# A change to a kernel

A Trainium2 kernel in raw Bass. Each change is traced through the code before it is run; then its result is given, and at the end why.

## The inputs

From the reference program:

~~~python
kernel_name = 'mk_seq_postln_d2_jaxref_r8_7d7fbb'
~~~

The reference program's inputs, by name, type and shape:

~~~text
L0_attn_x: float32 [4, 512, 256]
L0_attn_q_kernel: float32 [256, 256]
L0_attn_k_kernel: float32 [256, 64]
L0_attn_v_kernel: float32 [256, 64]
L0_attn_out_kernel: float32 [256, 256]
L0_ffn_router_w: float32 [8, 256]
L0_ffn_gate_up_proj: float32 [8, 256, 1024]
L0_ffn_down_proj: float32 [8, 512, 256]
L0_ffn_shared_gate_w: float32 [256, 512]
L0_ffn_shared_up_w: float32 [256, 512]
L0_ffn_shared_down_w: float32 [512, 256]
L1_attn_W_qkv: float32 [768, 256]
L1_attn_b_qkv: float32 [768]
L1_attn_W_out: float32 [256, 256]
L1_attn_b_out: float32 [256]
L1_ffn_w_up_q: int32 [1024, 256]
L1_ffn_w_up_scale: float32 [1024, 4]
L1_ffn_b_up: float32 [1024]
L1_ffn_w_up_lora_a: float32 [256, 16]
L1_ffn_w_up_lora_b: float32 [16, 1024]
L1_ffn_w_down_q: int32 [256, 1024]
L1_ffn_w_down_scale: float32 [256, 16]
L1_ffn_b_down: float32 [256]
L1_ffn_w_down_lora_a: float32 [1024, 16]
L1_ffn_w_down_lora_b: float32 [16, 256]
~~~

## The kernel

This version passes the check below. Parts that the changes do not touch are left out, as marked.

~~~python
from contextlib import ExitStack
import numpy as np
import concourse.bass as bass
from concourse import mybir
F32 = mybir.dt.float32
BF16 = mybir.dt.bfloat16
I32 = mybir.dt.int32
U32 = mybir.dt.uint32
ALU = mybir.AluOpType
ACT = mybir.ActivationFunctionType
AX = mybir.AxisListType
P = 128
B = 4
S = 512
C = 256
NC_ = C // P
NT = S // P
TT = B * NT
NH = 16
HD = C // NH
KV0 = 4
QK0 = C + KV0 * HD
QKV0 = C + 2 * KV0 * HD
E = 8
FE = 512
NF = FE // P
MT = TT + E - 1
HID = 1024
NK = HID // P
RANK = 16
BLOCK = 64
HG = NH // 4
Q_PARTS = (0, 0, 0, 1, 1, 2)
K_PARTS = (0, 1, 2, 0, 1, 0)
STACK = 6 * HD
LN_EPS = 1e-5
RMS_EPS = 1e-6
NEG = -1e30
MAXES = [(qt, h, 4 // (qt + 1) if qt < 2 else 1) for qt in range(NT)
         for h in range(0, NH, 4 // (qt + 1) if qt < 2 else 1)]
A_FILL = [
    "-F0 -F1 +X0 +X1", "-G0 -F2 -F3 +Q0", "-G1 -P0", "-P1 +Q1", "+Q2", "+Q3", "-N0 -N1", "-R0 -Sg0", "-Su0",
    "-Sg1 -Su1", "-Sg2", "+T0 +T1 +T2 -Su2", "-Sg3", "-Su3", "-D0", "-D1",
]
C_FILL = [
    "-cF0 -cF1 =cO0 +cL0", "-cG0 -cF2 -cF3 +cX0", "-cG1 -cP0 +cL1 +cX1", "-cP1 +cQ0 =cO1", "+cQ1 +cQ2", "+cQ3 +cV0 +cV1",
    "-cN0 -cN1 -cH0 -cH1", "-cH2 -cH3 +m -cH4 +m +m", "-cH5 +m +m +m -cH6 +m +m", "+m -cH7 +m +m +m +m",
    "+m +m -cD0 +m +m +m +m +m", "+m +m -cD1 +m +m +m +m +m +m", "+m +m +m -cD2 +m +m +m +m", "+m +m +m +m +m +m +m +m +m", "+cM0", "-cD3",
]
C_END = "-cF0 -cF1 -cG0 -cF2 -cF3 -cG1 -cP0 =cO0 -cP1 =cO1 -cN0 -cN1 " \
    "-cH0 -cH1 -cH2 -cH3 -cH4 -cH5 -cH6 -cH7 -cD0 -cD1 -cO0 -cD2 -cD3 -cO1"
C_START = """Wb0 Wat0 Wat1 Wat2 cL0 cL1 cX0 cX1 cQ0 cQ1 cQ2 cQ3 cV0 cV1 Wu0 Wul0 Wu1 Wul1 Wu2 Wul2 Wu3 Wul3
m m m m Wd0 m m Wdl0 m m m m Wd1 m m Wdl1 m m m m m Wd2 m m m m Wdl2 m m m m m Wd3 m m m m Wdl3 m m m m m m m m m m m m m m
cM0"""
A_END = "ID0 Wq0 Wq1 Wq2 Wo0"
DVE_ONLY = ("cL", "cO")
def expand(names, batch, m):
    steps = []
    for x in names.split():
        sign = x[0] if x[0] in "+-=" else ""
        x = x.lstrip("+-=")
        b = batch[sign]
        if x == "m":
            if 0 <= b < B:
                steps.append(("max", b, m[0]))
            m[0] += 1
        elif 0 <= b < B:
            steps.append((x[:-1], b, int(x[-1])))
    return steps
def attention_order(fill, name, ahead):
    steps = []
    last = B * len(fill) - 1
    for b in range(B):
        m = [0]
        for i, names in enumerate(fill):
            k = b * len(fill) + i
            if k == 0 or not ahead:
                steps.append((name + "S", b, i))
            if ahead and k < last:
                steps.append((name + "S", (k + 1) // len(fill), (k + 1) % len(fill)))
            steps += expand(names, {"-": b - 1, "+": b + 1, "=": b - 2}, m)
            steps.append((name + "P", b, i))
        assert m[0] in (0, len(MAXES))
    return steps
def ends(fill, sign, b):
    return expand(" ".join(x for names in fill for x in names.split() if x[0] == sign), {sign: b}, [0])
def a_order():
    last = ends(A_FILL, "-", B - 1)
    at = last.index(("R", B - 1, 0)) + 1
    return ([("rw", 0, 0)] + ends(A_FILL, "+", 0) + attention_order(A_FILL, "att", False) + last[:at] + [("RK", 0, 0)]
            + last[at:] + expand(A_END, {"": 0}, [0]))
def c_order():
    return (expand(C_START, {"": 0}, [0]) + attention_order(C_FILL, "catt", True)
            + expand(C_END, {"-": B - 1, "=": B - 2}, [0]))
def post_ln_layers(nc, ins, out):
    a_steps, c_steps = a_order(), c_order()
    shared = [s for s in a_steps + c_steps if "att" not in s[0] and s[0] not in DVE_ONLY]
    unit_no = {s: n for n, s in enumerate(shared)}
    with ExitStack() as ctx:
        words = (nc.sbuf_bytes_remaining() if callable(nc.sbuf_bytes_remaining) else nc.sbuf_bytes_remaining) // 32 * 8 - 8
        arena = ctx.enter_context(nc.sbuf_tensor("arena", [P, words], F32))
        ps = ctx.enter_context(nc.psum_tensor("ps", [P, 8, 512], F32))
        top = [0]
        def place(shape, dt=F32):
            n = int(np.prod(shape)) * (2 if dt == BF16 else 4)
            n = (n + 31) // 32 * 8
            at = top[0]
            top[0] += n
            assert top[0] <= words, (top[0] * 4, words * 4)
            ap = arena[:, at:at + n]
            if dt != F32:
                ap = ap.bitcast(dt)
            ap = ap[:, 0:int(np.prod(shape))]
            if len(shape) > 1:
                names = "abcd"[:len(shape)]
                ap = ap.rearrange(f"p ({' '.join(names)}) -> p {' '.join(names)}",
                                  **{x: s for x, s in zip(names[1:], shape[1:])})
            return ap
        ident = place([P])
        identb = place([P], BF16)
        upper = place([P])
        ones = place([P])
        negmask = place([P], BF16)
        cosb = place([NT, HD])
        sinb = place([NT, HD])
        iotae = place([E])
        iotaj = place([24])
        tok_id = place([TT])
        x_sb = place([TT, C])
        slot_i = place([TT], I32)
# ... lines 131 to 135 left out
        top[0] = dn_at
        q_stack = place([2, NH, S], BF16)
        assert top[0] <= after_dn
        top[0] = after_dn
        zone = top[0]
# ... lines 141 to 143 left out
        rot = place([NT, QK0])
        o_sb = place([HG, S])
        attn = place([2, C])
        zone_end = top[0]
# ... lines 148 to 168 left out
        mv = place([NT, 2])
        rden = place([NH])
        logits = place([NT, E])
        top8 = place([NT, 8])
# ... lines 173 to 198 left out
        yg = place([2, C])
        assert top[0] <= zone_end, (top[0], zone_end)
        top[0] = zone_end
        w1_qkv = place([NC_, 3 * C])
# ... lines 203 to 220 left out
        raw_end = top[0]
        assert top[0] <= small_at, (top[0], small_at)
        n_b = onehot.rearrange("p t e -> p (t e)")
        top[0] = gu_at
        cq_stack = place([2, NH, S], BF16)
        ck_stack = place([2, NH, S], BF16)
        assert top[0] <= dn_at
        top[0] = dn_at
        cv_aug = place([2, NT, NH, 2 * HD])
        hid_t = place([NK, S])
        assert top[0] <= after_dn
        top[0] = zone
        bv_b = place([C])
# ... lines 234 to 239 left out
        y2 = place([NT, C])
        mneg = place([NT, NH])
        mparts = place([NT, 2, NH], BF16)
        m_t = place([S], BF16)
        cattn = place([2, C])
        cresid = place([S])
        assert top[0] <= zone_end, (top[0], zone_end)
        top[0] = raw_at
        cparts = place([2, 3, S], BF16)
        qf = [place([S])]
        cprobs = place([2, 4, S])
# ... lines 251 to 256 left out
        scr = nc.dram_tensor("parts_dram", [2 * B, 3, 2 * C, S], BF16).ap()
        xs_dram = nc.dram_tensor("xs_dram", [TT * P, C], F32).ap()
        id_dram = nc.dram_tensor("id_dram", [MT * P, 1], F32).ap()
        yg_dram = nc.dram_tensor("yg_dram", [MT * P, C], F32).ap()
        def sem(name):
            return ctx.enter_context(nc.semaphore(name))
# ... lines 263 to 285 left out
        pv_done = sem("pv_done")
# ... lines 287 to 313 left out
        s_nat = sem("layer1_raw_loaded")
        s_bias = sem("layer1_bias_loaded")
        deq = sem("dequantised")
        bqk_ready = sem("qk_bias_ready")
        gathered = sem("rows_gathered")
        x2_ready = sem("x2_ready")
        qf_ready = sem("qk_biased")
        cparts_ready = sem("cparts_ready")
        cs_scr = [sem(f"cparts_in_dram{i}") for i in range(2)]
        cs_stack = [sem(f"cstacks_loaded{i}") for i in range(2)]
        mx_full = [sem(f"max_scores_full{i}") for i in range(2)]
        mx_done = [sem(f"max_done{i}") for i in range(2)]
        m_parts = sem("max_parts_ready")
        s_m = sem("max_rows_loaded")
        kones = sem("k_ones_ready")
        x3_ready = sem("x3_ready")
        y_ready = sem("y_ready")
        s_out = sem("out_stored")
        def bank(step):
            return ps[:, 6 + unit_no[step] % 2, :]
        def take(pe, step):
            u = unit_no[step]
            if u >= 2:
                pe.wait_ge(unit_free[u % 2], u // 2)
            return ps[:, 6 + u % 2, :]
        def filled(eng, step):
            u = unit_no[step]
            eng.wait_ge(unit_full[u % 2], u // 2 + 1)
            return ps[:, 6 + u % 2, :]
        def consumed(eng, step):
            u = unit_no[step]
            eng.wait_ge(unit_free[u % 2], u // 2 + 1)
        def full_of(step):
            return unit_full[unit_no[step] % 2]
        def free_of(step):
            return unit_free[unit_no[step] % 2]
        block = ctx.enter_context(nc.Block())
        head0, headc = NT * HG, NT * HG
        @block.sync
        def _(sp):
# ... lines 354 to 368 left out
            sp.dma_start(s_down, ins["shared_down_w"].rearrange("(c p) n -> p c n", p=P)).then_inc(s_w1, 16)
            def stacks(step, qs, ks, nk, s_done):
                for j in range(6):
                    rows = slice(HD * j, HD * (j + 1))
                    sp.dma_start(qs[rows, :, :], scr[step, Q_PARTS[j], 0:C, :].rearrange("(h d) n -> d h n", d=HD))\
                      .then_inc(s_done, 16)
                    sp.dma_start(ks[rows, 0:nk, :],
                                 scr[step, K_PARTS[j], C:C + nk * HD, :].rearrange("(h d) n -> d h n", d=HD))\
                      .then_inc(s_done, 16)
            def layer0_stacks(b):
                for i in range(3):
                    w = P if i < 2 else KV0 * HD
                    sp.wait_ge(parts_ready, 3 * b + i + 1)
                    sp.dma_start(scr[b, :, P * i:P * i + w, :].rearrange("r p n -> p r n"), parts[0:w, i % 2, :, :])\
                      .then_inc(s_scr[i % 2], 16)
                sp.wait_ge(s_scr[0], 32 * (b + 1))
                sp.wait_ge(s_scr[1], 16 * (b + 1))
                if b >= 2:
                    sp.wait_ge(pv_done, head0 * (b - 1))
                stacks(b, q_stack[:, b % 2], k_stack[:, b % 2], KV0, s_stack[b % 2])
            def gate_up_load(experts):
                for e in experts:
                    sp.dma_start(gu[:, e, :, :], ins["gate_up_proj"][e].rearrange("(c p) n -> p c n", p=P))\
                      .then_inc(s_gu, 16)
            def xs_store(b):
                sp.wait_ge(xs_ready, b + 1)
                sp.dma_start(xs_dram[S * b:S * (b + 1), :].rearrange("(t p) c -> p t c", p=P), xs).then_inc(s_xs, 16)
# ... lines 396 to 404 left out
            xs_store(1)
            layer0_stacks(3)
            xs_store(2)
            sp.wait_ge(pv_done, head0 * B)
            for e in range(E):
                sp.dma_start(dn[:, e, :, :], ins["down_proj"][e].rearrange("(f p) n -> p f n", p=P)).then_inc(s_dn, 16)
            xs_store(3)
            sp.wait_ge(s_scat, 16 * TT)
            sp.dma_start(id_row[0:MT, :], id_dram.rearrange("(j p) a -> j (p a)", p=P)).then_inc(s_idr, 16)
            consumed(sp, ("D", B - 1, 0))
            consumed(sp, ("D", B - 1, 1))
            sp.dma_start(n_qkv, ins["W_qkv"].rearrange("(r p) n -> p r n", p=P)).then_inc(s_proj, 16)
            sp.dma_start(n_o, ins["W_out"].rearrange("(r p) n -> p r n", p=P)).then_inc(s_proj, 16)
            for dst, src in ((n_up.bitcast(I32), ins["w_up_q"].rearrange("(r p) n -> p r n", p=P)),
                             (n_ups, ins["w_up_scale"].rearrange("(r p) n -> p r n", p=P)),
                             (n_dn.bitcast(I32), ins["w_down_q"].rearrange("(r p) n -> p r n", p=P)),
                             (n_dns, ins["w_down_scale"].rearrange("(r p) n -> p r n", p=P)),
                             (n_ua, ins["w_up_lora_a"].rearrange("(r p) n -> p r n", p=P)),
                             (n_ub[0:RANK], ins["w_up_lora_b"]),
                             (n_da, ins["w_down_lora_a"].rearrange("(r p) n -> p r n", p=P)),
                             (n_db[0:RANK], ins["w_down_lora_b"]),
                             (n_b[0:4], ins["b_qkv"][0:2 * C].rearrange("(r p) -> r p", p=P)),
                             (n_b[4:4 + NK], ins["b_up"].rearrange("(r p) -> r p", p=P))):
                sp.dma_start(dst, src).then_inc(s_nat, 16)
            def y_store(j, half):
                sp.wait_ge(y_sb, j + 1)
                sp.dma_start(yg_dram[bass.ds(j * P, P), :], yg[:, half, :]).then_inc(y_st[half], 16)
            y_store(0, 0)
            with sp.Fori(0, 10) as i:
                for d in (1, 2):
                    y_store(2 * i + d, d % 2)
            y_store(21, 1)
            y_store(22, 0)
            sp.wait_ge(y_full, MT)
            for dst, src in ((bv_b, ins["b_qkv"][2 * C:3 * C]), (bo_b, ins["b_out"]), (bd_b, ins["b_down"])):
                sp.dma_start(dst, src.rearrange("(a n) -> a n", a=1).to_broadcast([P, C])).then_inc(s_bias, 16)
            def out_store(b):
                for i in range(2):
                    sp.wait_ge(y_ready, 2 * b + i + 1)
                    sp.dma_start(out.rearrange("b (t p) c -> b p t c", p=P)[b][:, 2 * i:2 * i + 2, :],
                                 y2[:, 2 * i:2 * i + 2, :]).then_inc(s_out, 16)
            for b in range(B):
                for i in range(4):
                    sp.wait_ge(cparts_ready, 4 * b + i + 1)
                    sp.dma_start(scr[B + b, :, P * i:P * (i + 1), :].rearrange("r p n -> p r n"), cparts[:, i % 2, :, :])\
                      .then_inc(cs_scr[i % 2], 16)
                sp.wait_ge(cs_scr[0], 32 * (b + 1))
                sp.wait_ge(cs_scr[1], 32 * (b + 1))
                if b >= 2:
                    sp.wait_ge(pv_done, head0 * B + headc * (b - 1))
                stacks(B + b, cq_stack[:, b % 2], ck_stack[:, b % 2], NH, cs_stack[b % 2])
                consumed(sp, ("cM", b, 0))
                for j in range(2):
                    sp.dma_start(cq_stack[STACK + j:STACK + j + 1, b % 2, :, :], m_t[NH * j:NH * (j + 1), :])\
                      .then_inc(s_m, 16)
                if b >= 2:
                    out_store(b - 2)
            out_store(B - 2)
            out_store(B - 1)
            sp.wait_ge(s_out, 32 * B)
        @block.tensor
        def _(pe):
            def wide(step, pieces, inputs):
                dst = take(pe, step)
                for col, src, idn, rows in pieces:
                    n = src.shape[0]
                    last = nc.tensor.transpose(dst[0:rows, col:col + n], src, idn)
                last.then_inc(full_of(step), 1)
            def products(step, groups):
                dst = take(pe, step)
                for (rows, lo, hi), pairs in groups:
                    for n, (a, w) in enumerate(pairs):
                        last = nc.tensor.matmul(dst[0:rows, lo:hi], a, w, start=(n == 0), stop=(n == len(pairs) - 1))
                last.then_inc(full_of(step), 1)
            def cols(t):
                return slice(P * t, P * (t + 1))
            pe.wait_ge(s_const, 96)
            pe.wait_ge(s_ones, 2)
            for step in a_steps:
                n, b, i = step
                if n == "rw":
                    pe.wait_ge(s_w0, 96)
                    wide(step, [(E * c, silu_sb[0:E, cols(c)], ident[0:E, 0:E], P) for c in range(2)], None)
                elif n == "X":
                    pe.wait_ge(s_x[b], 16)
                    wide(step, [(P * (2 * t + c), x_sb[:, NT * b + 2 * i + t, cols(c)], ident, P)
                                for t in range(2) for c in range(2)], None)
                elif n == "Q":
                    consumed(pe, ("X", b, 0))
                    consumed(pe, ("X", b, 1))
                    products(step, [((P, 0, QKV0), [(x_t[:, c, cols(i)], w_qkv[:, c, :]) for c in range(2)])])
                elif n == "T":
                    pe.wait_ge(rope_done, b + 1)
                    w = P if i < 2 else KV0 * HD
                    wide(step, [(P * t, rot[:, t, P * i:P * i + w], ident, w) for t in range(NT)], None)
                elif n == "attS":
# ... lines 501 to 503 left out
                    for g in range(4):
                        last = nc.tensor.matmul(ps[:, g, :], k_stack[0:STACK, b % 2, hg, cols(kt)],
                                                q_stack[0:STACK, b % 2, 4 * hg + g, :], start=True, stop=True)
                        if g % 2:
                            last.then_inc(s_full[g // 2], 1)
                elif n == "attP":
                    k = head0 * b + i
                    hg, kt = i // NT, i % NT
                    if i == 0:
                        pe.wait_ge(v_ready, b + 1)
                    if kt == 0 and HG * b + hg >= 2:
                        pe.wait_ge(o_evac, HG * b + hg - 1)
                    for g in range(4):
                        if g % 2 == 0:
                            pe.wait_ge(exp_done[g // 2], k + 1)
                        last = nc.tensor.matmul(ps[32 * g:32 * g + 32, 4 + hg % 2, :], v_aug[:, kt, hg, :],
                                                probs[:, g, :], start=(kt == 0), stop=(kt == NT - 1))
                    last.then_inc(pv_done, 1)
                elif n == "F":
                    pe.wait_ge(o_evac, HG * (b + 1))
                    wide(step, [(P * hg, o_sb[:, hg, cols(i)], ident, P) for hg in range(HG)], None)
                elif n == "G":
                    consumed(pe, ("F", b, 2 * i))
# ... lines 527 to 542 left out
                elif n in ("Sg", "Su"):
                    pe.wait_ge(s_w1, 48)
                    w = s_gate if n == "Sg" else s_up
                    products(step, [((P, 0, S), [(w[:, c, cols(i)], x1_t[:, c, :]) for c in range(2)])])
                elif n == "D":
                    consumed(pe, ("Su", b, 2))
                    consumed(pe, ("Su", b, 3))
                    products(step, [((P, C * t, C * (t + 1)), [(h_t[:, f, cols(2 * i + t)], s_down[:, f, :])
                                                              for f in range(NF)]) for t in range(2)])
                elif n == "RK":
                    consumed(pe, ("R", B - 1, 0))
                    pe.wait_ge(topped, 2 * B)
# ... lines 555 to 566 left out
            def xg_turn(j, half, n, i):
                pe.wait_ge(xg_in[half], 16 * (i + 1))
                if n:
                    pe.wait_ge(xgt_sb, j)
                for c in range(2):
                    last = nc.tensor.transpose(ps[:, 4, cols(c)], xg[:, half, cols(c)], ident)
                last.then_inc(xgt_ps, 1)
            def gate_or_up(j, half, n, up, e):
                if not up:
                    pe.wait_ge(xgt_sb, j + 1)
                    if n >= 2:
                        pe.wait_ge(h_done, j - 1)
                for c in range(2):
                    last = nc.tensor.matmul(ps[:, 2 * half + up, :], xg_t[:, half, c, :],
                                            gu[:, e, c, FE * up:FE * (up + 1)], start=(c == 0), stop=(c == 1))
                last.then_inc(u_full if up else g_full, 1)
            def h_turn(j, half, n):
                pe.wait_ge(h_done, j + 1)
                if n:
                    pe.wait_ge(ht_sb, j)
                for f in range(NF):
                    last = nc.tensor.transpose(ps[:, 5, cols(f)], hh[:, half, cols(f)], ident)
                last.then_inc(ht_ps, 1)
            def down(j, half, n, e):
                pe.wait_ge(ht_sb, j + 1)
                if n >= 2:
                    pe.wait_ge(y_sb, j - 1)
                for f in range(NF):
                    last = nc.tensor.matmul(ps[:, 6 + half, 0:C], hh_t[:, half, f, :], dn[:, e, f, :],
                                            start=(f == 0), stop=(f == NF - 1))
                last.then_inc(y_full, 1)
            def expert(j):
                return pe.value_load(ej_i[0:1, bass.ds(j, 1)], min_val=0, max_val=E - 1)
            pe.wait_ge(experts_ready, 1)
            pe.wait_ge(s_gu, 16 * E)
# ... lines 602 to 609 left out
            def tile_body(j, half, n, i, last=0):
                if last < 2:
                    e1 = expert(j + 1)
                    gate_or_up(j + 1, 1 - half, n + 1, 0, e1)
                h_turn(j, half, n)
                if last < 1:
                    xg_turn(j + 2, half, n + 2, i)
                if last < 2:
                    gate_or_up(j + 1, 1 - half, n + 1, 1, e1)
                down(j, half, n, expert(j))
# ... lines 620 to 627 left out
            for step in c_steps:
# ... lines 629 to 651 left out
                elif n in ("cX", "cN"):
                    pe.wait_ge(x2_ready if n == "cX" else x3_ready, 2 * b + i + 1)
                    wide(step, [(P * (2 * t + c), x_sb[:, NT * b + 2 * i + t, cols(c)], ident, P)
                                for t in range(2) for c in range(2)], None)
# ... lines 656 to 663 left out
                elif n == "max":
                    qt, h0, nh = MAXES[i]
                    if i == 0:
                        pe.wait_ge(cs_stack[b % 2], 192 * (b // 2 + 1))
                    dst = take(pe, step)
                    w = P * (qt + 1)
# ... lines 670 to 682 left out
                elif n == "cattS":
                    hg, kt = i // NT, i % NT
                    k = head0 * B + headc * b + i
                    if i == 0:
                        pe.wait_ge(s_m, 32 * (b + 1))
                        pe.wait_ge(kones, 1)
                    for g in range(4):
# ... lines 690 to 696 left out
                elif n == "cattP":
# ... lines 698 to 701 left out
                    if kt == 0:
                        pe.wait_ge(o_evac, HG * (B + b) + hg - 1)
                    pe.wait_ge(masked, headc * b + i + 1)
                    for g in range(4):
                        last = nc.tensor.matmul(ps[32 * g:32 * g + 32, 4 + hg % 2, P * kt:S],
                                                cv_aug[:, b % 2, kt, 4 * hg + g, :],
                                                cprobs[:, i % 2, g, P * kt:S], start=(kt == 0), stop=(kt == NT - 1))
                    last.then_inc(pv_done, 1)
                elif n == "cF":
                    pe.wait_ge(o_evac, HG * (B + b + 1))
                    wide(step, [(P * hg, co_sb[:, hg, cols(i)], ident, P) for hg in range(HG)], None)
                elif n == "cG":
# ... lines 714 to 731 left out
        def _(act):
            copy = ACT.Copy
            for step in a_steps:
# ... lines 735 to 742 left out
                elif n == "T":
                    if 3 * b + i >= 2:
                        act.wait_ge(s_scr[i % 2], 32 * b if i == 0 else 16 * b if i == 1 else 32 * b + 16)
                    src = filled(act, step)
                    w = P if i < 2 else KV0 * HD
                    nc.scalar.activation(parts[0:w, i % 2, 0, :], src[0:w, :], copy).then_inc(part1, 1)
                elif n == "attS":
                    for p in range(2):
                        act.wait_ge(s_full[p], head0 * b + i + 1)
                        nc.scalar.activation(probs[:, 2 * p:2 * p + 2, :], ps[:, 2 * p:2 * p + 2, :], ACT.Exp)\
                          .then_inc(exp_done[p], 1)
# ... lines 754 to 767 left out
            def silu_tile(j, half, n):
                act.wait_ge(g_full, j + 1)
                if n >= 2:
                    act.wait_ge(h_done, j - 1)
                nc.scalar.activation(sg[:, half, :], ps[:, 2 * half, :], ACT.Silu).then_inc(sg_ready, 1)
            def ht_tile(j, half, n):
                act.wait_ge(ht_ps, j + 1)
                if n >= 2:
                    act.wait_ge(y_full, j - 1)
                nc.scalar.activation(hh_t[:, half, :, :].rearrange("p f n -> p (f n)"), ps[:, 5, :], copy)\
                  .then_inc(ht_sb, 1)
# ... lines 779 to 789 left out
            for step in c_steps:
# ... lines 791 to 803 left out
                elif n == "cQ":
                    src = filled(act, step)
                    if 4 * b + i >= 2:
                        act.wait_ge(cparts_ready, 4 * b + i - 1)
                    consumed(act, ("Wb", 0, 0))
                    act.wait_ge(bqk_ready, 1)
                    nc.scalar.activation(qf[i % 2], src, ACT.Identity, bias=b_qk[:, i:i + 1],
                                         scale=0.25 if i < 2 else 1.0).then_inc(free_of(step), 1)
                elif n == "cattS":
                    kt = i % NT
                    if headc * b + i >= 2:
                        act.wait_ge(pv_done, head0 * B + headc * b + i - 1)
                    for p in range(2):
                        act.wait_ge(s_full[p], head0 * B + headc * b + i + 1)
                        nc.scalar.activation(cprobs[:, i % 2, 2 * p:2 * p + 2, P * kt:S], ps[:, 2 * p:2 * p + 2, P * kt:S],
                                             ACT.Exp).then_inc(exp_done[p], 1)
                elif n == "cM":
                    src = filled(act, step).bitcast(BF16)
                    if b:
                        act.wait_ge(s_m, 32 * b)
                    nc.scalar.activation(m_t[0:2 * NH, :], src[0:2 * NH, 0:S], copy).then_inc(free_of(step), 1)
                elif n == "cH":
                    nc.scalar.activation(hid_t[:, i, :], filled(act, step), ACT.Relu, bias=b_up[:, i:i + 1])\
                      .then_inc(free_of(step), 1)
        @block.vector
        def _(v):
            done = [0]
            def link(ins_):
                done[0] += 1
                ins_.then_inc(dve, 1)
                v.wait_ge(dve, done[0])
            def tick(ins_):
                done[0] += 1
                ins_.then_inc(dve, 1)
            def settle():
                v.wait_ge(dve, done[0])
            def rsqrt(x, y, t):
                link(nc.vector.tensor_scalar(t.bitcast(I32), x.bitcast(I32), 1, None, ALU.arith_shift_right))
                link(nc.vector.tensor_scalar(y.bitcast(I32), t.bitcast(I32), -1.0, float(0x5F3759DF), ALU.mult, ALU.add))
                for _ in range(3):
                    link(nc.vector.tensor_tensor(t, y, y, ALU.mult))
                    link(nc.vector.scalar_tensor_tensor(out=t, in0=t, scalar=-0.5, in1=x, op0=ALU.mult, op1=ALU.mult))
                    link(nc.vector.scalar_tensor_tensor(out=y, in0=t, scalar=1.5, in1=y, op0=ALU.add, op1=ALU.mult))
            def stats(b, i, rows):
                for t in range(2):
                    tick(nc.vector.bn_stats(st[:, 2 * i + t, :], rows[:, t, :]))
                settle()
                for t in range(2):
                    tick(nc.vector.bn_aggr(mv[:, 2 * i + t, :], st[:, 2 * i + t, :]))
                settle()
            def normalise(dst, src, i, done_sem, n):
                half = mv[:, 2 * i:2 * i + 2, :]
                link(nc.vector.tensor_scalar(rs_a[:, 0:2], half[:, :, 1], LN_EPS, None, ALU.add))
                rsqrt(rs_a[:, 0:2], rs[:, 0:2], rs_b[:, 0:2])
                tick(nc.vector.tensor_scalar(dst[:, 0, :], src[:, 0, :], half[:, 0, 0:1], rs[:, 0:1], ALU.subtract, ALU.mult))
                nc.vector.tensor_scalar(dst[:, 1, :], src[:, 1, :], half[:, 1, 0:1], rs[:, 1:2], ALU.subtract, ALU.mult)\
                  .then_inc(done_sem, 1)
                settle()
                v.wait_ge(done_sem, n)
            def heads(src, dst, r, step):
                wide = src.rearrange("p (h r) -> p h r", r=2 * HD)
                link(nc.vector.reciprocal(r, wide[:, :, HD]))
                nc.vector.tensor_tensor(dst.rearrange("p (h d) -> p h d", d=HD), wide[:, :, 0:HD],
                                        r.unsqueeze(2).to_broadcast([P, NH, HD]), ALU.mult).then_inc(free_of(step), 1)
            nc.vector.memset(ones, 1.0).then_inc(s_ones, 1)
            nc.vector.memset(v_aug, 1.0).then_inc(s_ones, 1)
# ... lines 870 to 874 left out
            for step in a_steps:
# ... lines 876 to 907 left out
                elif n == "attS" and i == 0:
                    if b:
                        v.wait_ge(pv_done, head0 * b)
                    nc.vector.tensor_copy(v_aug[:, :, :, 0:HD], qkv[:, :, QK0:QKV0].rearrange("p t (h d) -> p t h d", d=HD))\
                      .then_inc(v_ready, 1)
                elif n == "T":
                    w = P if i < 2 else KV0 * HD
                    src = bank(step)
                    v.wait_ge(part1, 3 * b + i + 1)
# ... lines 917 to 925 left out
                elif n == "attP" and i % NT == NT - 1:
                    hg = i // NT
                    v.wait_ge(pv_done, head0 * b + i + 1)
                    nc.vector.tensor_copy(o_sb[:, hg, :], ps[:, 4 + hg % 2, :]).then_inc(o_evac, 1)
                elif n == "F":
# ... lines 931 to 941 left out
                elif n == "R":
# ... lines 943 to 945 left out
                    for t in range(NT):
                        last = nc.vector.max(top8[:, t, :], logits[:, t, :])
                        if t < NT - 1:
                            tick(last)
# ... lines 950 to 970 left out
                elif n == "D":
# ... lines 972 to 974 left out
                    nc.vector.tensor_tensor(rows, src, rows, ALU.add).then_inc(free_of(step), 1)
                elif n == "RK":
                    src = filled(v, step)
                    flat = "p t e -> p (t e)"
# ... lines 979 to 1011 left out
                elif n in ("Wq", "Wo"):
                    dst = w1_qkv[:, :, 2 * P * i:2 * P * (i + 1)] if n == "Wq" else w1_o
                    src = filled(v, step).rearrange("p (r c n) -> p r c n", r=2, c=2)
                    nc.vector.tensor_copy(dst.rearrange("p c (r n) -> p r c n", r=2), src).then_inc(free_of(step), 1)
            def xgt_tile(j, half, n):
                v.wait_ge(xgt_ps, j + 1)
                if n >= 2:
                    v.wait_ge(u_full, j - 1)
                nc.vector.tensor_copy(xg_t[:, half, :, :].rearrange("p c n -> p (c n)"), ps[:, 4, 0:C]).then_inc(xgt_sb, 1)
            def h_tile(j, half, n):
                v.wait_ge(sg_ready, j + 1)
                v.wait_ge(u_full, j + 1)
                if n >= 2:
                    v.wait_ge(ht_ps, j - 1)
                nc.vector.tensor_tensor(hh[:, half, :], ps[:, 2 * half + 1, :], sg[:, half, :], ALU.mult).then_inc(h_done, 1)
            def y_tile(j, half, n, i):
                v.wait_ge(y_full, j + 1)
                if n >= 2:
                    v.wait_ge(y_st[half], 16 * i)
                nc.vector.tensor_copy(yg[:, half, :], ps[:, 6 + half, 0:C]).then_inc(y_sb, 1)
            xgt_tile(0, 0, 0)
            xgt_tile(1, 1, 1)
            h_tile(0, 0, 0)
            xgt_tile(2, 0, 2)
            h_tile(1, 1, 1)
            y_tile(0, 0, 0, 0)
            xgt_tile(3, 1, 2)
            h_tile(2, 0, 2)
            y_tile(1, 1, 1, 0)
            with v.Fori(0, 9) as i:
                for d in (2, 3):
                    xgt_tile(2 * i + (d + 2), d % 2, 2)
                    h_tile(2 * i + (d + 1), 1 - d % 2, 2)
                    y_tile(2 * i + d, d % 2, 2, i + 1)
            xgt_tile(22, 0, 2)
            h_tile(21, 1, 2)
            y_tile(20, 0, 2, 10)
            h_tile(22, 0, 2)
            y_tile(21, 1, 2, 10)
            y_tile(22, 0, 2, 11)
            v.wait_ge(s_bias, 48)
            for step in c_steps:
                n, b, i = step
                if n == "Wat":
                    dst = ua_t if i == 0 else da_t[:, 512 * (i - 1):512 * i]
                    w = C if i == 0 else 512
                    nc.vector.tensor_copy(dst[0:RANK, :], filled(v, step)[0:RANK, 0:w]).then_inc(free_of(step), 1)
                elif n == "Wb":
                    src = filled(v, step)
                    tick(nc.vector.tensor_copy(b_up, src[:, 4:4 + NK]))
                    nc.vector.tensor_copy(b_qk, src[:, 0:4]).then_inc(free_of(step), 1)
                    consumed(v, step)
                    nc.vector.tensor_scalar(b_qk[:, 0:2], b_qk[:, 0:2], 0.25, None, ALU.mult).then_inc(bqk_ready, 1)
                elif n == "Wul":
                    c, half = i // 2, i % 2
                    consumed(v, ("Wu", 0, i))
                    dst = w_up[:, c, 512 * half:512 * half + 512]
                    nc.vector.tensor_tensor(dst, filled(v, step), dst, ALU.add).then_inc(free_of(step), 1)
                elif n == "Wdl":
                    consumed(v, ("Wd", 0, i))
                    dst = w_dn[:, 2 * i:2 * i + 2, :].rearrange("p r n -> p (r n)")
                    nc.vector.tensor_tensor(dst, filled(v, step), dst, ALU.add).then_inc(free_of(step), 1)
                elif n == "cL":
                    rows = x_sb[:, NT * b + 2 * i:NT * b + 2 * i + 2, :]
                    v.wait_ge(gathered, 16 * NT * (b + 1))
                    link(nc.vector.tensor_tensor(rows, rows, yrow[:, 2 * i:2 * i + 2, :], ALU.add))
                    stats(b, i, rows)
                    normalise(rows, rows, i, x2_ready, 2 * b + i + 1)
                elif n == "cQ":
                    s = i % 2
                    consumed(v, step)
                    if 4 * b + i >= 2:
                        v.wait_ge(cs_scr[i % 2], 16 * ((4 * b + i) // 2))
                    link(nc.vector.tensor_copy(cparts[:, s, 0, :], qf[s]))
                    link(nc.vector.tensor_tensor(cresid, qf[s], cparts[:, s, 0, :], ALU.subtract))
                    link(nc.vector.tensor_copy(cparts[:, s, 1, :], cresid))
                    nc.vector.tensor_tensor(cparts[:, s, 2, :], cresid, cparts[:, s, 1, :], ALU.subtract)\
                      .then_inc(cparts_ready, 1)
                elif n == "cV":
                    if b == 0 and i == 0:
                        v.wait_ge(kones, 1)
                    if b >= 2:
                        v.wait_ge(pv_done, head0 * B + headc * (b - 1))
                    src = filled(v, step).rearrange("p (t h d) -> p t h d", t=2, d=HD)
                    for t in range(2):
                        last = nc.vector.tensor_tensor(cv_aug[:, b % 2, 2 * i + t, :, 0:HD], src[:, t, :, :],
                                                       bv_b.rearrange("p (h d) -> p h d", d=HD), ALU.add)
                        if t == 0:
                            tick(last)
                    last.then_inc(free_of(step), 1)
                elif n == "max":
                    qt, h0, nh = MAXES[i]
                    w = P * (qt + 1)
                    if i == 0 and b:
                        v.wait_ge(m_parts, b)
                    nc.vector.tensor_reduce(mneg[:, qt, h0:h0 + nh],
                                            filled(v, step)[:, 0:nh * w].rearrange("p (h n) -> p h n", n=w),
                                            AX.X, ALU.max, negate=True).then_inc(free_of(step), 1)
                elif n == "cM":
                    consumed(v, ("max", b, len(MAXES) - 2))
                    consumed(v, ("max", b, len(MAXES) - 1))
                    link(nc.vector.tensor_copy(mparts[:, :, 0, :], mneg))
                    nc.vector.tensor_tensor(mparts[:, :, 1, :], mneg, mparts[:, :, 0, :], ALU.subtract).then_inc(m_parts, 1)
                elif n == "cattP" and i % NT == NT - 1:
                    hg = i // NT
                    v.wait_ge(pv_done, head0 * B + headc * b + i + 1)
                    nc.vector.tensor_copy(co_sb[:, hg, :], ps[:, 4 + hg % 2, :]).then_inc(o_evac, 1)
                elif n == "cF":
                    src = filled(v, step)
                    if i:
                        consumed(v, ("cF", b, i - 1))
                    heads(src, cattn[:, i % 2, :], rden, step)
                elif n == "cP":
                    rows = x_sb[:, NT * b + 2 * i:NT * b + 2 * i + 2, :]
                    src = filled(v, step).rearrange("p (t n) -> p t n", t=2)
                    nc.vector.tensor_tensor(rows, src, rows, ALU.add).then_inc(free_of(step), 1)
                    consumed(v, step)
# ... lines 1129 to 1131 left out
                elif n == "cD":
# ... lines 1133 to 1135 left out
                    link(nc.vector.tensor_tensor(row, row, bd_b, ALU.add))
                elif n == "cO":
                    rows = x_sb[:, NT * b + 2 * i:NT * b + 2 * i + 2, :]
                    stats(b, i, rows)
# ... lines 1140 to 1143 left out
        def _(pool):
            pool.wait_ge(slots_ready, 1)
            pool.wait_ge(s_zero, 16)
            pool.wait_ge(s_w0, 96)
            for t in range(TT):
                nc.gpsimd.indirect_dma_start(out=id_dram, out_offset=bass.IndirectOffsetOnAxis(ap=slot_i[:, t:t + 1], axis=0),
                                             in_=tok_id[:, t:t + 1], in_offset=None).then_inc(s_scat, 16)
            consumed(pool, ("ID", 0, 0))
            pool.wait_ge(s_xs, 16 * B)
            for j in range(MT):
                if j >= 2:
                    pool.wait_ge(xgt_ps, j - 1)
                nc.gpsimd.indirect_dma_start(out=xg[:, j % 2, :], out_offset=None, in_=xs_dram,
                                             in_offset=bass.IndirectOffsetOnAxis(ap=ids[:, j:j + 1], axis=0))\
                  .then_inc(xg_in[j % 2], 16)
            pool.wait_ge(s_nat, 16 * 10)
            nc.gpsimd.tensor_scalar(n_up, n_up.bitcast(I32), 7.5, None, ALU.subtract).then_inc(poolc, 1)
            pool.wait_ge(poolc, 1)
            up4 = n_up.rearrange("p r (k j) -> p (r k) j", j=BLOCK)
            nc.gpsimd.tensor_tensor(up4, up4, n_ups.rearrange("p r k -> p (r k)").unsqueeze(2)
                                    .to_broadcast([P, NK * C // BLOCK, BLOCK]), ALU.mult).then_inc(deq, 1)
            pool.wait_ge(deq, 1)
            nc.gpsimd.tensor_scalar(n_dn, n_dn.bitcast(I32), 7.5, None, ALU.subtract).then_inc(poolc, 1)
            pool.wait_ge(poolc, 2)
            dn4 = n_dn.rearrange("p r (k j) -> p (r k) j", j=BLOCK)
            nc.gpsimd.tensor_tensor(dn4, dn4, n_dns.rearrange("p r k -> p (r k)").unsqueeze(2)
                                    .to_broadcast([P, 2 * HID // BLOCK, BLOCK]), ALU.mult).then_inc(deq, 1)
            pool.wait_ge(deq, 2)
            pool.wait_ge(y_st[0], 16 * (MT // 2 + 1))
            pool.wait_ge(y_st[1], 16 * (MT // 2))
            pool.wait_ge(y_full, MT)
            def gather(b):
                for t in range(NT):
                    nc.gpsimd.indirect_dma_start(out=yrow[:, t, :], out_offset=None, in_=yg_dram,
                                                 in_offset=bass.IndirectOffsetOnAxis(ap=slot_i[:, NT * b + t:NT * b + t + 1],
                                                                                     axis=0)).then_inc(gathered, 16)
            gather(0)
            ones2 = ck_stack[STACK:STACK + 2].rearrange("p r h n -> p (r h n)")
            nc.gpsimd.memset(cv_aug, 1.0).then_inc(poolc, 1)
            pool.wait_ge(poolc, 3)
            nc.gpsimd.memset(ones2, 1.0).then_inc(kones, 1)
            pool.wait_ge(kones, 1)
            for step in c_steps:
                n, b, i = step
                if n == "cL" and i == 1 and b + 1 < B:
                    pool.wait_ge(x2_ready, 2 * b + 2)
                    gather(b + 1)
                elif n == "cattS":
                    k = head0 * B + headc * b + i
                    kt = i % NT
                    pool.wait_ge(exp_done[0], k + 1)
                    pool.wait_ge(exp_done[1], k + 1)
                    diag = cprobs[:, i % 2, :, P * kt:P * (kt + 1)]
                    nc.gpsimd.affine_select(out=diag, in_=diag, compare_op=ALU.is_ge, fill=0.0, base=0,
                                            pattern=[[0, 4], [1, P]], channel_multiplier=-1).then_inc(masked, 1)
_NAMES = {
# ... lines 1200 to 1208 left out
def shape_constants():
# ... lines 1210 to 1216 left out
    def tiled(a):
        return np.ascontiguousarray(a.reshape(NT, P, HD).transpose(1, 0, 2))
    i = np.arange(P)
    return {
        "ident": np.eye(P, dtype=f), "upper": (i[:, None] < i[None, :]).astype(f), "cos": tiled(cos), "sin": tiled(sin),
        "iotae": np.tile(np.arange(E, dtype=f), (P, 1)), "tok_id": np.ascontiguousarray(np.arange(TT * P, dtype=f).reshape(TT, P).T), "iotaj": np.tile(np.arange(24, dtype=f), (P, 1)),
    }
def build(nc, arrays):
    args = {n: nc.dram_tensor(f"in_{n}", a.shape, mybir.dt.from_np(a.dtype), kind="ExternalInput").ap()
            for n, a in arrays.items()}
    out = nc.dram_tensor("out_0", (B, S, C), F32, kind="ExternalOutput").ap()
    post_ln_layers(nc, args, out)
def kernel(**inputs):
    import concourse.bacc as bacc
    from concourse.bass_utils import run_bass_kernel_spmd
    nc = bacc.Bacc("TRN2", target_bir_lowering=False, num_devices=1)
    arrays = {short: np.ascontiguousarray(inputs[name]) for short, name in _NAMES.items()}
    arrays.update(shape_constants())
    build(nc, arrays)
    r = run_bass_kernel_spmd(nc, [{f"in_{n}": a for n, a in arrays.items()}], core_ids=[0])
    return r.results[0]["out_0"]
~~~

## The check

Each version is built for the chip and then run in the instruction-level simulator with its race detector on. The run must end, and the outputs must be finite and agree with the reference within bounds. A version can fail by a data race, a semaphore race, a deadlock, NaN or inf, wrong values, a read of memory that it has not written, or a refusal by the build. The simulator fills memory that was never written with NaN and refuses most reads of bytes that still belong to an earlier tile.

## Change 1, to the kernel above

~~~diff
--- before.py
+++ after.py
@@ -38,60 +38,60 @@
 NEG = -1e30
 MAXES = [(qt, h, 4 // (qt + 1) if qt < 2 else 1) for qt in range(NT)
          for h in range(0, NH, 4 // (qt + 1) if qt < 2 else 1)]
-A_FILL = [
-    "-F0 -F1 +X0 +X1", "-G0 -F2 -F3 +Q0", "-G1 -P0", "-P1 +Q1", "+Q2", "+Q3", "-N0 -N1", "-R0 -Sg0", "-Su0",
-    "-Sg1 -Su1", "-Sg2", "+T0 +T1 +T2 -Su2", "-Sg3", "-Su3", "-D0", "-D1",
-]
-C_FILL = [
-    "-cF0 -cF1 =cO0 +cL0", "-cG0 -cF2 -cF3 +cX0", "-cG1 -cP0 +cL1 +cX1", "-cP1 +cQ0 =cO1", "+cQ1 +cQ2", "+cQ3 +cV0 +cV1",
-    "-cN0 -cN1 -cH0 -cH1", "-cH2 -cH3 +m -cH4 +m +m", "-cH5 +m +m +m -cH6 +m +m", "+m -cH7 +m +m +m +m",
-    "+m +m -cD0 +m +m +m +m +m", "+m +m -cD1 +m +m +m +m +m +m", "+m +m +m -cD2 +m +m +m +m", "+m +m +m +m +m +m +m +m +m", "+cM0", "-cD3",
-]
-C_END = "-cF0 -cF1 -cG0 -cF2 -cF3 -cG1 -cP0 =cO0 -cP1 =cO1 -cN0 -cN1 " \
-    "-cH0 -cH1 -cH2 -cH3 -cH4 -cH5 -cH6 -cH7 -cD0 -cD1 -cO0 -cD2 -cD3 -cO1"
-C_START = """Wb0 Wat0 Wat1 Wat2 cL0 cL1 cX0 cX1 cQ0 cQ1 cQ2 cQ3 cV0 cV1 Wu0 Wul0 Wu1 Wul1 Wu2 Wul2 Wu3 Wul3
-m m m m Wd0 m m Wdl0 m m m m Wd1 m m Wdl1 m m m m m Wd2 m m m m Wdl2 m m m m m Wd3 m m m m Wdl3 m m m m m m m m m m m m m m
-cM0"""
-A_END = "ID0 Wq0 Wq1 Wq2 Wo0"
+A_START = "X0 X1 Q0 Q1 Q2 Q3 T0 T1 T2"
+A_FIRST = "+X0 +X1 | +Q0 | | +Q1 | +Q2 | +Q3 | | | | | | +T0 +T1 +T2 | | | | |"
+A_MID = """-F0 -F1 +X0 +X1 | -G0 -F2 -F3 +Q0 | -G1 -P0 | -P1 +Q1 | +Q2 | +Q3 | -N0 -N1 | -R0 -Sg0 | -Su0 |
+-Sg1 -Su1 | -Sg2 | +T0 +T1 +T2 -Su2 | -Sg3 | -Su3 | -D0 | -D1 |"""
+A_LAST = """-F0 -F1 | -G0 -F2 -F3 | -G1 -P0 | -P1 | | | -N0 -N1 | -R0 -Sg0 | -Su0 | -Sg1 | -Su1 | -Sg2 -Su2 | -Sg3 |
+-Su3 | -D0 | -D1 |"""
+A_END = "-F0 -F1 -G0 -F2 -F3 -G1 -P0 -P1 -N0 -N1 -R0 RK0 -Sg0 -Su0 -Sg1 -Su1 -Sg2 -Su2 -Sg3 -Su3 -D0 -D1 ID0 Wq0 Wq1 Wq2 Wo0"
+C_START = """Wb0 Wat0 Wat1 Wat2 Wu0 Wul0 Wu1 Wul1 cL0 Wu2 Wul2 Wu3 Wul3 cL1 Wd0 Wdl0 cX0 cX1 cQ0 cQ1 +cL0 cQ2 cQ3 cV0 cV1
+Wd1 Wdl1 Wd2 Wdl2 Wd3 Wdl3 +cL1 m m m m m +cX0 m m +cX1 m m m m +cQ0 m m m m m +cQ1 m m m m m +cQ2 m m m m
+m +cQ3 m m m m m +cV0 m m m +cV1 m m m m m m m m m m cM0"""
+C_FIRST = """| | +m +m | +m +m +m +m | +m +m +m | +m +m +m | +m +m +m | +m +m +m | +m +m +m +m | +m +m +m |
++m +m +m | +m +m +m | +m +m +m +m | +m +m +m +m +m +m +m +m +m | +cM0 >cL0 | >cL1 |"""
+C_MID = """-cF0 -cF1 +cX0 | -cG0 -cF2 -cF3 +cX1 +cQ0 | -cG1 -cP0 +cQ1 | -cP1 +cQ2 | +cQ3 =cO0 | +cV0 +cV1 =cO1 |
+-cN0 -cN1 -cH0 -cH1 | -cH2 +m +m -cH3 +m +m -cH4 +m +m | -cH5 +m +m -cH6 +m +m | +m -cH7 +m +m +m +m |
++m +m +m -cD0 +m +m +m | +m +m -cD1 +m +m +m | +m +m +m -cD2 +m +m +m | +m +m +m +m +m +m +m +m +m +m +m +m | +cM0 >cL0 | -cD3 >cL1 |"""
+C_LAST = """-cF0 -cF1 | -cG0 -cF2 -cF3 | -cG1 -cP0 | -cP1 =cO0 | =cO1 | -cN0 -cN1 | -cH0 -cH1 | -cH2 | -cH3 | -cH4 | -cH5 |
+-cH6 | -cH7 | -cD0 | -cD1 | -cD2 -cD3 |"""
+C_END = """-cF0 -cF1 -cG0 -cF2 -cF3 -cG1 -cP0 =cO0 -cP1 =cO1 -cN0 -cN1 -cH0 -cH1 -cH2 -cH3 -cH4 -cH5 -cH6 -cH7
+-cD0 -cD1 -cO0 -cD2 -cD3 -cO1"""
 DVE_ONLY = ("cL", "cO")
-def expand(names, batch, m):
+def expand(names, b, m):
     steps = []
     for x in names.split():
-        sign = x[0] if x[0] in "+-=" else ""
-        x = x.lstrip("+-=")
-        b = batch[sign]
+        sign = x[0] if x[0] in "=-+>" else ""
+        to = b + {"=": -2, "-": -1, "+": 1, ">": 2}[sign] if sign else 0
+        x = x[len(sign):]
         if x == "m":
-            if 0 <= b < B:
-                steps.append(("max", b, m[0]))
+            if to < B:
+                steps.append(("max", to, m[0]))
             m[0] += 1
-        elif 0 <= b < B:
-            steps.append((x[:-1], b, int(x[-1])))
+        elif 0 <= to < B:
+            steps.append((x[:-1], to, int(x[-1])))
     return steps
-def attention_order(fill, name, ahead):
+def attention_order(fills, name, ahead):
     steps = []
-    last = B * len(fill) - 1
-    for b in range(B):
+    last = B * NT * HG - 1
+    for b, fill in enumerate(fills):
         m = [0]
-        for i, names in enumerate(fill):
-            k = b * len(fill) + i
+        for i, names in enumerate(fill.split("|")[:NT * HG]):
+            k = b * NT * HG + i
             if k == 0 or not ahead:
                 steps.append((name + "S", b, i))
             if ahead and k < last:
-                steps.append((name + "S", (k + 1) // len(fill), (k + 1) % len(fill)))
-            steps += expand(names, {"-": b - 1, "+": b + 1, "=": b - 2}, m)
+                steps.append((name + "S", (k + 1) // (NT * HG), (k + 1) % (NT * HG)))
+            steps += expand(names, b, m)
             steps.append((name + "P", b, i))
-        assert m[0] in (0, len(MAXES))
+        assert m[0] in (0, len(MAXES)), m
     return steps
-def ends(fill, sign, b):
-    return expand(" ".join(x for names in fill for x in names.split() if x[0] == sign), {sign: b}, [0])
 def a_order():
-    last = ends(A_FILL, "-", B - 1)
-    at = last.index(("R", B - 1, 0)) + 1
-    return ([("rw", 0, 0)] + ends(A_FILL, "+", 0) + attention_order(A_FILL, "att", False) + last[:at] + [("RK", 0, 0)]
-            + last[at:] + expand(A_END, {"": 0}, [0]))
+    return ([("rw", 0, 0)] + expand(A_START, 0, [0]) + attention_order([A_FIRST, A_MID, A_MID, A_LAST], "att", False)
+            + expand(A_END, B, [0]))
 def c_order():
-    return (expand(C_START, {"": 0}, [0]) + attention_order(C_FILL, "catt", True)
-            + expand(C_END, {"-": B - 1, "=": B - 2}, [0]))
+    return (expand(C_START, 0, [0]) + attention_order([C_FIRST, C_MID, C_MID, C_LAST], "catt", True)
+            + expand(C_END, B, [0]))
 def post_ln_layers(nc, ins, out):
     a_steps, c_steps = a_order(), c_order()
     shared = [s for s in a_steps + c_steps if "att" not in s[0] and s[0] not in DVE_ONLY]
@@ -1049,7 +1049,6 @@
             h_tile(22, 0, 2)
             y_tile(21, 1, 2, 10)
             y_tile(22, 0, 2, 11)
-            v.wait_ge(s_bias, 48)
             for step in c_steps:
                 n, b, i = step
                 if n == "Wat":
@@ -1089,6 +1088,7 @@
                       .then_inc(cparts_ready, 1)
                 elif n == "cV":
                     if b == 0 and i == 0:
+                        v.wait_ge(s_bias, 48)
                         v.wait_ge(kones, 1)
                     if b >= 2:
                         v.wait_ge(pv_done, head0 * B + headc * (b - 1))
~~~

### Trace

1. The diff, in order.
   - `A_FILL` becomes `A_START`, `A_FIRST`, `A_MID`, `A_LAST` and an `A_END` that holds the layer 0 tail. It touches the shared PSUM banks 6 and 7 through `unit_no`.
   - `C_FILL` becomes `C_FIRST`, `C_MID`, `C_LAST`. `C_START` and the fills move `cL`, `cX`, `cQ`, `cV`, and batch 1's are now in `C_START`. Buffers are `yrow`, `x_sb`, `qf`, `cparts`, `cv_aug`; semaphores are `x2_ready`, `gathered`, `cparts_ready`, `cs_scr`.
   - `expand` takes one batch and gains the sign `>` (plus 2). `attention_order` takes a list of fills and splits at `|`.
   - `ends` goes; `a_order` and `c_order` call `expand` directly.
   - `v.wait_ge(s_bias, 48)` moves from before the c loop to `cV` of batch 0, i = 0.
   - No sync, tensor, scalar or gpsimd line changes.

2. Does an unsigned name in `A_END` vanish, since `b` is B = 4? `to = b + {...}[sign] if sign else 0` parses as `(b + ...) if sign else 0`. So `RK0`, `ID0`, `Wq0` get batch 0, and `-F0` gets 3. All are kept, and the old position of `RK` after `R` is reproduced.

3. Do the fills have 16 slots, in the old layer 0 order? `A_FIRST` has X in slot 0, Q0 in 1, Q1 in 3, Q2 in 4, Q3 in 5 and T in 11, as `A_FILL` had. `A_MID` equals `A_FILL`. `A_LAST` has N in 6, R Sg0 in 7, Su0 in 8, Sg1 in 9, Su1 in 10, Sg2 Su2 in 11, Sg3 in 12, Su3 in 13, D0 in 14 and D1 in 15. Su1 moves one slot later, yet the sequence of shared units is unchanged. Layer 0 keeps its dependencies.

4. Does the assertion on `m[0]` hold? `len(MAXES)` is 4 + 8 + 16 + 16 = 44. `C_FIRST`: 2+4+3+3+3+3+4+3+3+3+4+9 = 44. `C_MID`: 6+4+5+6+5+6+12 = 44. `C_LAST`: 0. `C_START`, which has no assertion: 25 on its second line and 19 on its third, 44. The order builds.

5. Does `cL` keep its batch sequence? `C_START` gives (0,0), (0,1), (1,0), (1,1); `C_FIRST` at b = 0 gives batch 2 by `>`; `C_MID` at b = 1 gives batch 3, and at b = 2 batch 4 is dropped. `x2_ready` counts 1 to 8 in order. Pool issues `gather(1)` at step (cL,0,1) after `pool.wait_ge(x2_ready, 2)`, and DVE waits `gathered` >= 128 for batch 1. At (cL,1,1) it waits for 4 and issues `gather(2)`. Each overwrite of `yrow` follows its last reader.

6. The moved bias wait: who reads `bv_b` first? `cV` of (0,0), now right behind the wait. The printed `bd_b` reader, `cD`, comes later on the same DVE stream; the reader of `bo_b` is in left-out lines. The DMAs start after `y_full` reaches MT, which DVE's `y_tile(22, ...)` also waits for. No earlier DVE step printed reads a bias row.

7. Now `cQ` of batch 1 in `C_START`. Printed order: `+cX0 m m +cX1 m m m m +cQ0 ... +cQ1 ... +cQ2 ... +cQ3 ... +cV0 ... +cV1 ... cM0`. So DVE meets (cQ,1,0) to (cQ,1,3) before (cM,0,0). In the passing code `C_START` ended with cM0 of batch 0 and batch 1's `cQ` came afterwards, in the first fill. Does anything on another queue depend on that?

8. DVE's slot wait is `v.wait_ge(cs_scr[i % 2], 16 * ((4 * b + i) // 2))`.
   - (0,0), (0,1): none.
   - (0,2): `cs_scr[0]` >= 16. (0,3): `cs_scr[1]` >= 16.
   - (1,0): `cs_scr[0]` >= 32. (1,1): `cs_scr[1]` >= 32. Both come from batch 0's four stores.
   - (1,2): `cs_scr[0]` >= 16 * (6 // 2) = 48.
   - (1,3): `cs_scr[1]` >= 48.

9. Who brings `cs_scr[0]` to 48? Only the sync queue's `cparts` store, on even i. Batch 0's stores at i = 0 and 2 give 32. The third is batch 1, i = 0, in the next trip of `for b in range(B)`. At the end of trip b = 0 stands `consumed(sp, ("cM", b, 0))`, ahead of that store.

10. What satisfies that wait? `consumed` waits for `unit_free[u % 2] >= u // 2 + 1`, with u the unit of (cM,0,0). Can other increments reach it? The units are numbered in step order, and (cQ,1,2), (cQ,1,3), the remaining `max` steps and both `cV` steps precede it. Its bank's count also needs the preceding units freed, so it cannot be met early. ACT frees the unit with the copy into `m_t`, after PE fills it. Even apart from PE's left-out `cM` lines, DVE must first retire later `max` steps and `cV` units of batch 1 on these two banks, since `take` holds PE until they are freed.

11. The cycle is therefore: DVE at (cQ,1,2) waits for `cs_scr[0]` = 48; sync waits for cM of batch 0 to be consumed before issuing the store that gives 48; cM needs DVE to pass (cQ,1,2). Could an engine bypass its own wait? DVE and sync each run one in-order program, and the wait precedes the `cparts` write. Nothing else increments `cs_scr[0]`.

12. Does execution reach this point? `m` of batch 0 needs `cs_stack[0]` >= 192, from 12 DMAs after batch 0's four `cQ`, all earlier. (cQ,1,0) and (cQ,1,1) pass with 32, and `cparts_ready` reaches 6. ACT at (cQ,1,2) waits `cparts_ready` >= 5, which is met. ACT consumes that unit, and DVE passes its `consumed` wait and stops at the 48 wait.

13. Do later batches have it as well? Batch 2's `cQ` stands in `C_MID` at b = 1, after `+cM0` of `C_FIRST` (cM of batch 1), so sync has been released. Only the prologue holds the cycle.

14. Weighing. The order strings build, layer 0 is unchanged in substance, and the moved `s_bias` wait still guards its first printed reader. The cycle of step 11 involves only printed lines and fixed counts, and holds on every schedule. Nothing printed before it shows a race. The forecast is a hang in the prologue of layer 1, with `cs_scr[0]` stuck at 32.

Verdict before the run: it deadlocks (chance of passing: 3 in 100).

### Result

The version deadlocked.

~~~text
DeadlockException: Deadlock detected!
simulate(): machine quiescent with 26 timeline(s) still parked — deadlock:
  core 0 I-2539: parked on SemWait { wait: SyncWait { sync_type: semaphore, id: 118, ant_name: Some("unit_free1"), wait_mode: sem_ge_imm, wait_value: Some(91), wait_reg: None }, receive_overhead_ns: 29 }
  core 0 I-260: parked on SemWait { wait: SyncWait { sync_type: semaphore, id: 118, ant_name: Some("unit_free1"), wait_mode: sem_ge_imm, wait_value: Some(104), wait_reg: None }, receive_overhead_ns: 0 }
  core 0 I-5113: parked on SemWait { wait: SyncWait { sync_type: semaphore, id: 115, ant_name: Some("unit_full0"), wait_mode: sem_ge_imm, wait_value: Some(94), wait_reg: None }, receive_overhead_ns: 4 }
  core 0 I-6893: parked on SemWait { wait: SyncWait { sync_type: semaphore, id: 170, ant_name: Some("cparts_in_dram0"), wait_mode: sem_ge_imm, wait_value: Some(48), wait_reg: None }, receive_overhead_ns: 7 }
[cut]
~~~

## Trying a fix

Step 11 holds: `cparts_in_dram0`, wanted at 48, is `cs_scr[0]`. Batch 1's stores must precede sync's wait for batch 0's `cM`. The same slip at batch 3: `out_store(0)` precedes its stores, while `C_MID` puts `=cO0` after `+cQ2`, so 112 is unreachable.

~~~diff
--- before.py
+++ after.py
@@ -444,9 +444,14 @@
                     sp.dma_start(out.rearrange("b (t p) c -> b p t c", p=P)[b][:, 2 * i:2 * i + 2, :],
                                  y2[:, 2 * i:2 * i + 2, :]).then_inc(s_out, 16)
-            for b in range(B):
+            def cparts_store(b):
                 for i in range(4):
                     sp.wait_ge(cparts_ready, 4 * b + i + 1)
                     sp.dma_start(scr[B + b, :, P * i:P * (i + 1), :].rearrange("r p n -> p r n"), cparts[:, i % 2, :, :])\
                       .then_inc(cs_scr[i % 2], 16)
+            for b in range(B):
+                if b != 1:
+                    cparts_store(b)
+                if b >= 3:
+                    out_store(b - 3)
                 sp.wait_ge(cs_scr[0], 32 * (b + 1))
                 sp.wait_ge(cs_scr[1], 32 * (b + 1))
@@ -454,10 +459,11 @@
                     sp.wait_ge(pv_done, head0 * B + headc * (b - 1))
                 stacks(B + b, cq_stack[:, b % 2], ck_stack[:, b % 2], NH, cs_stack[b % 2])
+                if b == 0:
+                    cparts_store(1)
                 consumed(sp, ("cM", b, 0))
                 for j in range(2):
                     sp.dma_start(cq_stack[STACK + j:STACK + j + 1, b % 2, :, :], m_t[NH * j:NH * (j + 1), :])\
                       .then_inc(s_m, 16)
-                if b >= 2:
-                    out_store(b - 2)
+            out_store(B - 3)
             out_store(B - 2)
             out_store(B - 1)
~~~

Batch 1's four stores now follow batch 0's stack loads and precede the `cM` wait, so `cs_scr[0]` reaches 48 and 64. `out_store(0)` follows batch 3's stores, ahead of its stacks; the other output stores keep their order after the loop. Every count stays the same, and batch 1's first store comes after the wait for 32. The remaining risk lies in left-out lines: reuse of transposed inputs under the new order, and the `cO` waits on `s_out`. Chance of passing: 82 in 100.

The patched version passed the check.

The pass confirms that both waits are met in the simulator; the patched version was not run on a chip. It cures the fault and keeps the change's new order. No run tested the batch 1 or batch 3 hunks alone. Batch 1's stack loads still follow the wait for `cM` of batch 0, and batch 3's stack loads still follow both halves of `out_store(0)`, as they did before the patch.

## Why change 1 failed

The deciding rule comes from the code: each queue's waits block what follows in its own program. Before the change, batch 1's `cQ` steps came after `cM0`, and `=cO0` and `=cO1` came ahead of `+cQ2`, so sync's fixed batch loop agreed with the step lists. A chip would hang too (not run): the Trainium skill's page on debugging hangs lists an unsatisfiable set of semaphore waits as a cause.

The trace in hindsight. The forecast was right, by the right cause. Steps 8 to 11 decided it.

Step 13 is false: "Only the prologue holds the cycle". In `C_MID` at b = 2, (cQ,3,2) needs `cs_scr[0]` >= 16 * (14 // 2) = 112. Batches 0 to 2 give 96. The next store waits behind `out_store(0)` in sync's trip 2, whose `y_ready` comes from `=cO0`, now after `+cQ3` (the lines of `cO` that raise `y_ready` are left out, so this link is inferred from the names and from `out_store`'s waits). That is a second cycle, not run, since the first stops the kernel. The patched version removes it too, by storing batch 3's parts before `out_store(0)`.

The result settles step 12: execution does reach (cQ,1,2). Step 10 left PE's `cM` lines unseen but did not rest on them.

To carry over. When a change reorders steps in a list that several queues follow, check each queue that keeps its own hard-coded order: for every moved wait, find the trip that issues the missing increment and what that queue waits for first, in the prologue and in every later batch.
